# A change to a kernel

A Trainium2 kernel in Tile for eight cores. Each change is traced through the code before it is run; then its result is given, and at the end why.

## The inputs

From the reference program:

~~~python
kernel_name = 'mk_prb_d1_jaxref_r8_7d6433'
~~~

The reference program's inputs, by name, type and shape, before any split over the cores:

~~~text
L0_attn_x: bfloat16 [8, 512, 128]
L0_attn_W_Q: bfloat16 [128, 128]
L0_attn_W_K: bfloat16 [128, 128]
L0_attn_W_V: bfloat16 [128, 128]
L0_attn_W_O: bfloat16 [128, 128]
L0_ffn_Wg: bfloat16 [8, 128]
L0_ffn_W1: bfloat16 [8, 352, 128]
L0_ffn_W2: bfloat16 [8, 128, 352]
L0_ffn_W3: bfloat16 [8, 352, 128]
~~~

## The kernel

This version passes the check below. Lines that stand in the diff are not repeated here, as marked.

~~~python
import math
import numpy as np
from concourse import bass, mybir
from concourse.kernels.custom_comms.mesh import tile_mesh_allgather_device
F32 = mybir.dt.float32
I32 = mybir.dt.int32
BF16 = mybir.dt.bfloat16
AF = mybir.ActivationFunctionType
ALU = mybir.AluOpType
AX = mybir.AxisListType
NT = 4
NH = 16
HD = 8
NG = 4
NE = 8
HID = 352
CAP = 192
CH = [(0, 128), (128, 128), (256, 96)]
ALL8 = ("core_a", "core_b", "hbm")
GROUPS = [list(range(8))]
STAND = 1.3
ISQ = 1.0 / math.sqrt(HD)
def input_shard_spec():
    return {
        "L0_attn_x": (ALL8, None, None),
        "L0_ffn_W1": (ALL8, None, None),
        "L0_ffn_W2": (ALL8, None, None),
        "L0_ffn_W3": (ALL8, None, None),
    }
def rope_table():
    inv = 1.0 / 10000.0 ** (np.arange(0, HD, 2, dtype=np.float32) / HD)
    t = (4 * np.arange(128)[:, None] + np.arange(4)[None, :]).astype(np.float32)
    f = t[:, :, None] * inv[None, None, :].astype(np.float32)
    cos = np.repeat(np.cos(f), 2, axis=-1)
    sin = np.repeat(np.sin(f), 2, axis=-1)
    sin[..., 0::2] *= -1.0
    return np.stack([cos, sin], axis=1).astype(np.float32).reshape(128, 64)
# ... lines 38 to 50 stand in the diff
            return mmp.tile(shape, dt, tag="mm", name=name)
        xt = cp.tile([128, NT, 128], BF16, name="xt")
        nc.sync.dma_start(out=xt[:], in_=x[0].rearrange("(p i) d -> p i d", i=NT))
        wn = cp.tile([128, 4, 128], BF16, name="wn")
        gn = cp.tile([8, 128], BF16, name="gn")
# ... lines 56 to 67 stand in the diff
            nc.sync.dma_start(
                out=en[:, k, 0:2, :], in_=ins[nm][0, 0:256, :].rearrange("(c p) d -> p c d", p=128)
# ... lines 70 to 93 stand in the diff
            out=tri[:], in_=tri[:], compare_op=ALU.is_ge, fill=0.0, base=0,
            pattern=[[1, 128]], channel_multiplier=-1,
        )
        G.affine_select(
# ... lines 98 to 111 stand in the diff
        xT = cp.tile([128, NT, 128], BF16, name="xT")
        S.copy(xT[:], px[:])
        st = cp.tile([128, NT, 6], F32, name="st")
        mv = cp.tile([128, NT, 2], F32, name="mv")
        for i in range(NT):
# ... lines 117 to 194 stand in the diff
            Sn = rtab[:, 1].unsqueeze(2).to_broadcast([128, NT, 8, HD])
            a = wk.tile([128, NT, 8, HD], F32, name="ra")
            b = wk.tile([128, NT, 8, HD], F32, name="rb")
            q = wk.tile([128, NT, 8, HD], F32, name="rq")
            E.tensor_tensor(b[:, :, :, 0::2], P[:, :, :, 1::2], Sn[:, :, :, 0::2], op=ALU.mult)
# ... lines 200 to 391 stand in the diff
                    sc[:, jj, :],
                    lhsT=QT[g][32 * j : 32 * j + 25, 1, kc * 128 : kc * 128 + 128],
# ... lines 394 to 463 stand in the diff
        )
        nc.sync.dma_start(
            out=out[:, :, :].rearrange("b (p i) d -> p b (i d)", i=NT), in_=full[:]
        )
~~~

## The check

Each version is built for the chip and then run in the instruction-level simulator with its race detector on. The run must end, and the outputs must be finite and agree with the reference within bounds. A version can fail by a data race, a semaphore race, a deadlock, NaN or inf, wrong values, a read of memory that it has not written, or a refusal by the build. The simulator fills memory that was never written with NaN and refuses most reads of bytes that still belong to an earlier tile. Tile gives a tile its slot at its first write; tiles of one tag take their slots in the order in which the code first writes them, while other ready work may be reordered; a deadlock over slots is found when the kernel is built.

## Change 1, to the kernel above

~~~diff
--- before.py
+++ after.py
@@ -38,13 +38,15 @@
 def kernel(tc, ins, outs):
     nc = tc.nc
     x, out = ins["L0_attn_x"], outs[0]
+    ET_ = mybir.EngineType
     with (
         tc.sbuf_pool(name="c", bufs=1) as cp,
         tc.sbuf_pool(name="w", bufs=2) as wk,
-        tc.sbuf_pool(name="pt", bufs=3) as ptp,
+        tc.sbuf_pool(name="pt", bufs=5) as ptp,
         tc.psum_pool(name="sc", bufs=2) as scp,
         tc.psum_pool(name="av", bufs=1) as avp,
         tc.psum_pool(name="mm", bufs=3) as mmp,
+        tc.manual_schedule(engines={ET_.PE, ET_.Activation, ET_.DVE, ET_.Pool}),
     ):
         V, G, S, T = nc.vector, nc.gpsimd, nc.scalar, nc.tensor
         def mm(shape, dt, name):
@@ -56,12 +58,11 @@
         tab = cp.tile([128, 2, NT, HD], F32, name="tab")
         nc.scalar.dma_start(out=wn[:, 0, :], in_=ins["L0_attn_W_Q"][:, :])
         nc.sync.dma_start(out=wn[:, 1, :], in_=ins["L0_attn_W_K"][:, :])
-        nc.scalar.dma_start(
+        nc.scalar.dma_start(out=wn[:, 2, :], in_=ins["L0_attn_W_V"][:, :])
+        nc.sync.dma_start(
             out=tab[:].rearrange("p a i d -> p (a i d)"), in_=nc.inline_tensor(rope_table(), name="rope")[:, :]
         )
-        nc.sync.dma_start(out=wn[:, 2, :], in_=ins["L0_attn_W_V"][:, :])
         nc.scalar.dma_start(out=gn[:], in_=ins["L0_ffn_Wg"][:, :])
-        nc.sync.dma_start(out=wn[:, 3, :], in_=ins["L0_attn_W_O"][:, :])
         en = cp.tile([128, 2, 3, 128], BF16, name="en")
         e2 = cp.tile([128, HID], BF16, name="e2")
         for k, nm in enumerate(["L0_ffn_W1", "L0_ffn_W3"]):
@@ -70,24 +71,28 @@
             )
             nc.sync.dma_start(out=en[0:96, k, 2, :], in_=ins[nm][0, 256:352, :])
         nc.sync.dma_start(out=e2[:], in_=ins["L0_ffn_W2"][0])
+        nc.sync.dma_start(out=wn[:, 3, :], in_=ins["L0_attn_W_O"][:, :])
         ident = cp.tile([128, 128], BF16, name="ident")
         G.memset(ident[:], 0.0)
         G.affine_select(
             out=ident[:], in_=ident[:], compare_op=ALU.not_equal, fill=1.0, base=0,
             pattern=[[-1, 128]], channel_multiplier=1,
         )
+        warm = cp.tile([128, 1], F32, name="warm")
+        V.memset(warm[:], 0.0)
+        S.activation(warm[:], warm[:], AF.Exp)
         negones = cp.tile([128, 128], BF16, name="negones")
         V.memset(negones[:], -1.0)
-        ones = cp.tile([128, 128], BF16, name="ones")
-        V.memset(ones[:], 1.0)
         qp = [cp.tile([128, NT, 4, 32], BF16, name=f"qp{g}") for g in range(NG)]
         kp = [cp.tile([128, NT, 4, 32], BF16, name=f"kp{g}") for g in range(NG)]
         QT = [cp.tile([128, 2, 512], BF16, name=f"QT{g}") for g in range(NG)]
-        for g in range(NG):
-            V.memset(qp[g][:, :, :, 24:32], 0.0)
-            V.memset(kp[g][:, :, :, 24:32], -1.0)
-        vaug = cp.tile([128, NT, NH, 9], BF16, name="vaug")
-        V.memset(vaug[:, :, :, 8:9], 1.0)
+        vaug = cp.tile([128, NT, NH, 32], BF16, name="vaug")
+        twice = float(np.frombuffer(np.array([0x3F803F80], np.uint32).tobytes(), np.float32)[0])
+        V.memset(kp[0][:, :, :, 24:32], -1.0)
+        V.memset(qp[0][:, :, :, 24:32], 0.0)
+        V.memset(vaug[:, :, :, 8:32].bitcast(F32), twice)
+        mhalf = cp.tile([128, NT], F32, name="mhalf")
+        G.memset(mhalf[:], -0.5)
         tri = cp.tile([128, 128], BF16, name="tri")
         G.memset(tri[:], 1.0)
         G.affine_select(
@@ -98,14 +103,12 @@
             out=tri[:], in_=tri[:], compare_op=ALU.not_equal, fill=-1024.0, base=0,
             pattern=[[-1, 128]], channel_multiplier=1,
         )
-        iota = cp.tile([128, CAP], F32, name="iota")
-        G.iota(iota[:], pattern=[[1, CAP]], base=0, channel_multiplier=0, allow_small_or_imprecise_dtypes=True)
-        iob = cp.tile([128, CAP], BF16, name="iob")
-        G.tensor_copy(iob[:], iota[:])
-        ET = HID * 2 + 3 * 128
-        mine = cp.tile([128, ET], BF16, name="mine")
-        every = cp.tile([128, NE, ET], BF16, name="every")
-        G.memset(mine[96:128, 2 * HID + 256 :], 0.0)
+        A = scp.tile([128, 2, 512], F32, tag="sc", name="A")
+        B = scp.tile([128, 2, 1024], BF16, tag="sc", name="B")
+        pj0 = A[:, 0, 0:256].rearrange("p (i c) -> p i c", i=NT)
+        wb0 = A[:, 0, 256:320]
+        pV = A[:, 1, :].rearrange("p (i c) -> p i c", i=NT)
+        Av = avp.tile([128, 512], F32, tag="av", name="Av")
         px = mm([128, 4, 128], BF16, "px")
         for i in range(NT):
             T.transpose(px[:, i, :], xt[:, i, :], ident[:])
@@ -117,78 +120,70 @@
             V.bn_stats(st[:, i, :], xt[:, i, :])
         for i in range(NT):
             V.bn_aggr(mv[:, i, :], st[:, i, :])
+        rs = cp.tile([128, NT], F32, name="rs")
+        rs2 = cp.tile([128, NT], F32, name="rs2")
+        rs2b = cp.tile([128, NT, 128], BF16, name="rs2b")
+        nmr = cp.tile([128, NT], F32, name="nmr")
+        G.tensor_scalar(rs2[:], mv[:, :, 1], 1e-5, None, op0=ALU.add)
+        G.tensor_tensor(rs[:], rs2[:], mhalf[:], op=ALU.pow)
+        G.tensor_tensor(rs2[:], rs[:], rs[:], op=ALU.mult)
+        G.tensor_copy(rs2b[:], rs2[:].unsqueeze(2).to_broadcast([128, NT, 128]))
+        G.tensor_tensor(nmr[:], mv[:, :, 0], rs[:], op=ALU.mult)
+        G.tensor_scalar(nmr[:], nmr[:], -1.0, None, op0=ALU.mult)
         WT = cp.tile([128, 392], BF16, name="WT")
-        woT = cp.tile([128, 128], BF16, name="woT")
         w4 = WT[:, 0:256].rearrange("p (g k c) -> p g k c", g=4, k=2)
         pw = mm([128, 2, 128], BF16, "pw")
-        T.transpose(pw[:, 0, :], wn[:, 0, :], ident[:])
-        S.copy(w4[:, :, 0, :], pw[:, 0, :].rearrange("p (g c) -> p g c", g=4))
-        T.transpose(pw[:, 1, :], wn[:, 1, :], ident[:])
-        S.copy(w4[:, :, 1, :], pw[:, 1, :].rearrange("p (g c) -> p g c", g=4))
-        hv = cp.tile([128, NT], F32, name="hv")
-        V.tensor_scalar(hv[:], mv[:, :, 1], 1e-5, None, op0=ALU.add)
-        rs = cp.tile([128, NT], F32, name="rs")
-        V.tensor_scalar(rs[:].bitcast(I32), hv[:].bitcast(I32), -0.5, 1597463007.0, op0=ALU.mult, op1=ALU.add)
-        nw = cp.tile([128, NT], F32, name="nw")
-        for _ in range(3):
-            V.tensor_tensor(nw[:], rs[:], rs[:], op=ALU.mult)
-            V.scalar_tensor_tensor(nw[:], nw[:], -0.5, hv[:], op0=ALU.mult, op1=ALU.mult)
-            V.scalar_tensor_tensor(rs[:], nw[:], 1.5, rs[:], op0=ALU.add, op1=ALU.mult)
+        for k in range(2):
+            T.transpose(pw[:, k, :], wn[:, k, :], ident[:])
+            S.copy(w4[:, :, k, :], pw[:, k, :].rearrange("p (g c) -> p g c", g=4))
+        wvc = cp.tile([128, 128], BF16, name="wvc")
+        wvs = cp.tile([128, 1], F32, name="wvs")
         rtab = cp.tile([128, 2, NT, HD], F32, name="rtab")
+        V.tensor_reduce(wvs[:], wn[:, 2, :], axis=AX.X, op=ALU.add)
+        V.tensor_scalar(wvs[:], wvs[:], 1.0 / 128, None, op0=ALU.mult)
+        V.tensor_scalar(wvc[:], wn[:, 2, :], wvs[:, 0:1], None, op0=ALU.subtract)
         V.tensor_tensor(
             rtab[:], tab[:], rs[:].unsqueeze(1).unsqueeze(3).to_broadcast([128, 2, NT, HD]), op=ALU.mult
         )
-        rs2 = cp.tile([128, NT], F32, name="rs2")
-        V.tensor_tensor(rs2[:], rs[:], rs[:], op=ALU.mult)
-        pjs = [scp.tile([128, 2, 512], F32, tag="sc", name=f"pj{k}") for k in range(2)]
-        pj = [pjs[i // 2][:, i % 2, :] for i in range(NT)]
-        wb = avp.tile([128, 512], F32, tag="av", name="wb")
-        wbs = cp.tile([128, 392], F32, name="wbs")
-        pp = cp.tile([128, NT, 392], F32, name="pp")
-        def project(lo, hi):
-            T.matmul(wb[:, lo:hi], lhsT=negones[:], rhs=WT[:, lo:hi], start=True, stop=True)
-            S.copy(wbs[:, lo:hi], wb[:, lo:hi])
-            for i in range(NT):
-                T.matmul(pj[i][:, lo:hi], lhsT=xT[:, i, :], rhs=WT[:, lo:hi], start=True, stop=True)
-        def centre(lo, hi):
-            for i in range(NT):
-                V.scalar_tensor_tensor(
-                    pp[:, i, lo:hi], wbs[:, lo:hi], mv[:, i, 0:1], pj[i][:, lo:hi], op0=ALU.mult, op1=ALU.add
-                )
-        project(0, 64)
-        centre(0, 64)
-        sq = cp.tile([128, NT, 256], F32, name="sq")
+        wbs = cp.tile([128, 264], F32, name="wbs")
+        pp = cp.tile([128, NT, 264], F32, name="pp")
+        T.matmul(wb0, lhsT=negones[:], rhs=WT[:, 0:64], start=True, stop=True)
+        S.copy(wbs[:, 0:64], wb0)
+        for i in range(NT):
+            T.matmul(pj0[:, i, :], lhsT=xT[:, i, :], rhs=WT[:, 0:64], start=True, stop=True)
+        for i in range(NT):
+            V.scalar_tensor_tensor(
+                pp[:, i, 0:64], wbs[:, 0:64], mv[:, i, 0:1], pj0[:, i, :], op0=ALU.mult, op1=ALU.add
+            )
         nq = cp.tile([128, NT, 32], F32, name="nq")
         nk = cp.tile([128, NG, NT, 4], BF16, name="nk")
         zz_ = cp.tile([128, NT, 16], F32, name="zz_")
         zi = cp.tile([128, NT, 16], I32, name="zi")
-        def square(g, n):
-            S.activation(sq[:, :, g * 64 : (g + n) * 64], pp[:, :, g * 64 : (g + n) * 64], AF.Square)
-        def standin(g, n):
-            V.tensor_reduce(
-                nq[:, :, g * 8 : (g + n) * 8],
-                sq[:, :, g * 64 : (g + n) * 64].rearrange("p i (h d) -> p i h d", d=HD),
-                axis=AX.X, op=ALU.add,
+        def norms(g):
+            sq = wk.tile([128, NT, 8, HD], F32, name="sq")
+            P = pp[:, :, g * 64 : g * 64 + 64].rearrange("p i (h d) -> p i h d", h=8)
+            if g == 0:
+                S.activation(sq[:], P, AF.Square)
+            else:
+                G.tensor_tensor(sq[:], P, P, op=ALU.mult)
+            G.tensor_tensor(sq[:, :, :, 0:4], sq[:, :, :, 0:4], sq[:, :, :, 4:8], op=ALU.add)
+            G.tensor_tensor(sq[:, :, :, 0:2], sq[:, :, :, 0:2], sq[:, :, :, 2:4], op=ALU.add)
+            G.tensor_tensor(nk[:, g], sq[:, :, 4:8, 0], sq[:, :, 4:8, 1], op=ALU.add)
+            o = nq[:, :, g * 8 : g * 8 + 4]
+            G.tensor_tensor(o, sq[:, :, 0:4, 0], sq[:, :, 0:4, 1], op=ALU.add)
+            G.tensor_tensor(o, o, rs2[:].unsqueeze(2).to_broadcast([128, NT, 4]), op=ALU.mult)
+        def ksum(g, ps):
+            for i in range(NT):
+                T.matmul(ps, lhsT=rs2b[:, i, :], rhs=nk[:, g, i, :], start=(i == 0), stop=(i == NT - 1))
+        def standin(g, ps):
+            zs = zz_[:, :, g * 4 : g * 4 + 4]
+            zo = zi[:, :, g * 4 : g * 4 + 4]
+            V.scalar_tensor_tensor(
+                zs, nq[:, :, g * 8 : g * 8 + 4], STAND * STAND / 512,
+                ps.unsqueeze(1).to_broadcast([128, NT, 4]), op0=ALU.mult, op1=ALU.mult,
             )
-            V.tensor_tensor(
-                nq[:, :, g * 8 : (g + n) * 8], nq[:, :, g * 8 : (g + n) * 8],
-                rs2[:].unsqueeze(2).to_broadcast([128, NT, 8 * n]), op=ALU.mult,
-            )
-            ps = mm([128, 16], F32, "ps")
-            for gg in range(g, g + n):
-                V.tensor_copy(nk[:, gg], nq[:, :, gg * 8 + 4 : gg * 8 + 8])
-                for i in range(NT):
-                    T.matmul(
-                        ps[:, gg * 4 : gg * 4 + 4], lhsT=ones[:], rhs=nk[:, gg, i, :], start=(i == 0), stop=(i == NT - 1)
-                    )
-                zs = zz_[:, :, gg * 4 : gg * 4 + 4]
-                V.scalar_tensor_tensor(
-                    zs, nq[:, :, gg * 8 : gg * 8 + 4], STAND * STAND / 512,
-                    ps[:, gg * 4 : gg * 4 + 4].unsqueeze(1).to_broadcast([128, NT, 4]), op0=ALU.mult, op1=ALU.mult,
-                )
-                zo = zi[:, :, gg * 4 : gg * 4 + 4]
-                V.tensor_scalar(zo, zs.bitcast(I32), 0.5, 531919360.0, op0=ALU.mult, op1=ALU.add)
-                V.tensor_copy(qp[gg][:, :, :, 24], zo.bitcast(F32))
+            V.tensor_scalar(zo, zs.bitcast(I32), 0.5, 531919360.0, op0=ALU.mult, op1=ALU.add)
+            V.tensor_copy(qp[g][:, :, :, 24], zo.bitcast(F32))
         def rope(g, E):
             P = pp[:, :, g * 64 : g * 64 + 64].rearrange("p i (h d) -> p i h d", h=8)
             C = rtab[:, 0].unsqueeze(2).to_broadcast([128, NT, 8, HD])
@@ -200,192 +195,215 @@
             E.tensor_tensor(b[:, :, :, 1::2], P[:, :, :, 0::2], Sn[:, :, :, 1::2], op=ALU.mult)
             E.tensor_tensor(a[:], P, C, op=ALU.mult)
             E.tensor_tensor(q[:], a[:], b[:], op=ALU.add)
+            D = S.copy if E is V else G.tensor_copy
+            E.tensor_copy(kp[g][:, :, :, 0:8], q[:, :, 4:8, :])
             E.tensor_copy(qp[g][:, :, :, 0:8], q[:, :, 0:4, :])
-            E.tensor_copy(kp[g][:, :, :, 0:8], q[:, :, 4:8, :])
-            D = S.copy if E is V else G.tensor_copy
+            D(kp[g][:, :, :, 8:16], q[:, :, 4:8, :])
             D(qp[g][:, :, :, 16:24], q[:, :, 0:4, :])
-            D(kp[g][:, :, :, 8:16], q[:, :, 4:8, :])
+            E.tensor_tensor(kp[g][:, :, :, 16:24], q[:, :, 4:8, :], kp[g][:, :, :, 0:8], op=ALU.subtract)
             E.tensor_tensor(qp[g][:, :, :, 8:16], q[:, :, 0:4, :], qp[g][:, :, :, 0:8], op=ALU.subtract)
-            E.tensor_tensor(kp[g][:, :, :, 16:24], q[:, :, 4:8, :], kp[g][:, :, :, 0:8], op=ALU.subtract)
-        def flip(g):
-            pq = mm([128, 2, 512], BF16, "pq")
-            for k, src in ((1, kp[g]), (0, qp[g])):
-                for i in range(NT):
-                    T.transpose(
-                        pq[:, k, i * 128 : i * 128 + 128], src[:, i].rearrange("p j c -> p (j c)"), ident[:]
-                    )
-            if g == 0:
-                S.copy(QT[g][:, 1], pq[:, 1])
-                V.tensor_copy(QT[g][:, 0], pq[:, 0])
-            else:
-                V.tensor_copy(QT[g][:], pq[:])
-        square(0, 1)
+        pqs = {}
+        def flip(g, k):
+            if k == 1:
+                pqs[g] = mm([128, 2, 512], BF16, "pq")
+            for i in range(NT):
+                T.transpose(
+                    pqs[g][:, k, i * 128 : i * 128 + 128],
+                    (qp[g], kp[g])[k][:, i].rearrange("p j c -> p (j c)"), ident[:],
+                )
+        pvT = B[:, 1, 512:640]
+        pgT = B[:, 1, 640:648]
+        norms(0)
+        T.transpose(pvT, wvc[:], ident[:])
+        T.transpose(pgT, gn[:], ident[0:8, 0:8])
+        S.copy(WT[:, 264:392], pvT)
+        S.copy(WT[:, 256:264], pgT)
+        for i in range(NT):
+            T.matmul(pV[:, i, :], lhsT=xT[:, i, :], rhs=WT[:, 264:392], start=True, stop=True)
+        wbr = Av[:, 0:200]
+        T.matmul(wbr, lhsT=negones[:], rhs=WT[:, 64:264], start=True, stop=True)
+        S.copy(wbs[:, 64:264], wbr)
+        rest = []
+        for i in range(NT):
+            if i % 2 == 0:
+                r = mm([128, 2, 200], F32, "rest")
+            rest.append(r[:, i % 2, :])
+            T.matmul(rest[i], lhsT=xT[:, i, :], rhs=WT[:, 64:264], start=True, stop=True)
+        ET = HID * 2 + 3 * 128
+        mine = cp.tile([128, ET], BF16, name="mine")
+        every = cp.tile([128, NE, ET], BF16, name="every")
+        pe = [B[:, 0, 0:384], B[:, 0, 384:768], B[:, 1, 0:384]]
+        for k in range(2):
+            for c, (o, n) in enumerate(CH):
+                T.transpose(pe[k][:, o : o + n], en[0:n, k, c, :], ident[0:n, 0:n])
         rope(0, V)
-        standin(0, 1)
-        flip(0)
-        pv = mm([128, 2, 128], BF16, "pv")
-        T.transpose(pv[:, 0, :], wn[:, 2, :], ident[:])
-        T.transpose(pv[:, 1, 0:8], gn[:], ident[0:8, 0:8])
-        S.copy(WT[:, 264:392], pv[:, 0, :])
-        S.copy(WT[:, 256:264], pv[:, 1, 0:8])
-        project(64, 392)
-        centre(64, 392)
-        square(1, 3)
-        G.tensor_tensor(
-            vaug[:, :, :, 0:8], pp[:, :, 264:392].rearrange("p i (h d) -> p i h d", h=NH),
-            rs[:].unsqueeze(2).unsqueeze(3).to_broadcast([128, NT, NH, 8]), op=ALU.mult,
-        )
+        for k in range(2):
+            S.copy(mine[:, k * HID : k * HID + HID], pe[k][:, 0:HID])
+        ps0 = Av[:, 256:260]
+        ksum(0, ps0)
+        standin(0, ps0)
+        flip(0, 1)
+        flip(0, 0)
+        for i in range(NT):
+            S.mul(vaug[:, i, :, 0:8], pV[:, i, :].rearrange("p (h d) -> p h d", h=NH), rs[:, i : i + 1])
+        S.copy(QT[0][:, 1], pqs[0][:, 1])
+        V.tensor_copy(QT[0][:, 0], pqs[0][:, 0])
+        for c, (o, n) in enumerate(CH):
+            T.transpose(pe[2][0:n, c * 128 : c * 128 + 128], e2[:, o : o + n], ident[:])
+        S.copy(mine[:, 2 * HID : 2 * HID + 256], pe[2][:, 0:256])
+        S.copy(mine[0:96, 2 * HID + 256 :], pe[2][0:96, 256:384])
+        G.memset(mine[96:128, 2 * HID + 256 :], 0.0)
+        tile_mesh_allgather_device(tc, every[:], mine[:], "R p f -> S p R f", replica_groups=GROUPS)
+        for g in range(1, NG):
+            G.memset(qp[g][:, :, :, 24:32], 0.0)
+            G.memset(kp[g][:, :, :, 24:32], -1.0)
+        iota = cp.tile([128, CAP], F32, name="iota")
+        G.iota(iota[:], pattern=[[1, CAP]], base=0, channel_multiplier=0, allow_small_or_imprecise_dtypes=True)
+        iob = cp.tile([128, CAP], BF16, name="iob")
+        G.tensor_copy(iob[:], iota[:])
+        ones = cp.tile([128, 128], BF16, name="ones")
+        G.memset(ones[:], 1.0)
+        xn = cp.tile([128, NT, 128], BF16, name="xn")
+        def centre(lo, hi):
+            for i in range(NT):
+                V.scalar_tensor_tensor(
+                    pp[:, i, lo:hi], wbs[:, lo:hi], mv[:, i, 0:1], rest[i][:, lo - 64 : hi - 64],
+                    op0=ALU.mult, op1=ALU.add,
+                )
         lg = cp.tile([128, NT, NE], F32, name="lg")
-        V.tensor_tensor(lg[:], pp[:, :, 256:264], rs[:].unsqueeze(2).to_broadcast([128, NT, NE]), op=ALU.mult)
-        xn = cp.tile([128, NT, 128], BF16, name="xn")
-        def routing1():
-            for i in range(NT):
-                V.tensor_scalar(
-                    xn[:, i, :], xt[:, i, :], mv[:, i, 0:1], rs[:, i : i + 1], op0=ALU.subtract, op1=ALU.mult
-                )
         m8 = cp.tile([128, NT, 8], F32, name="m8")
         sel = cp.tile([128, NT, NE], BF16, name="sel")
         posf = cp.tile([128, NT, NE], F32, name="posf")
         ex = cp.tile([128, NT, NE], F32, name="ex")
         cwb = cp.tile([128, NT, NE], BF16, name="cwb")
-        def routing2():
+        z1 = cp.tile([128, NT], F32, name="z1")
+        z2 = cp.tile([128, NT], F32, name="z2")
+        pos = {}
+        def route_a():
+            V.tensor_tensor(lg[:], pp[:, :, 256:264], rs[:].unsqueeze(2).to_broadcast([128, NT, NE]), op=ALU.mult)
             for i in range(NT):
                 V.max(m8[:, i, :], lg[:, i, :])
             V.tensor_tensor(sel[:], lg[:], m8[:, :, 1:2].to_broadcast([128, NT, NE]), op=ALU.is_ge)
-            pos = mm([128, NT, NE], F32, "pos")
-            T.matmul(pos[:], lhsT=tri[:], rhs=sel[:], start=True, stop=False, skip_group_check=True)
+            V.tensor_tensor(ex[:], lg[:], m8[:, :, 0:1].to_broadcast([128, NT, NE]), op=ALU.subtract)
+        def route_b():
+            p = pos[0] = mm([128, NT, NE], F32, "pos")
+            T.matmul(p[:], lhsT=tri[:], rhs=sel[:], start=True, stop=False, skip_group_check=True)
             for k in range(1, NT):
                 T.matmul(
-                    pos[:, k:NT, :], lhsT=ones[:], rhs=sel[:, 0 : NT - k, :], start=False, stop=(k == NT - 1),
+                    p[:, k:NT, :], lhsT=ones[:], rhs=sel[:, 0 : NT - k, :], start=False, stop=(k == NT - 1),
                     skip_group_check=True,
                 )
-            V.tensor_scalar(posf[:], pos[:], 1024.0, None, op0=ALU.add)
-            V.tensor_tensor(ex[:], lg[:], m8[:, :, 0:1].to_broadcast([128, NT, NE]), op=ALU.subtract)
             S.activation(ex[:], ex[:], AF.Exp)
-        def routing3():
-            z1 = cp.tile([128, NT], F32, name="z1")
-            z2 = cp.tile([128, NT], F32, name="z2")
+        def route_c():
+            V.tensor_scalar(posf[:], pos[0][:], 1024.0, None, op0=ALU.add)
+        def route_d():
             V.tensor_reduce(z1[:], ex[:], axis=AX.X, op=ALU.add)
             V.tensor_tensor(ex[:], sel[:], ex[:], op=ALU.mult)
             V.tensor_reduce(z2[:], ex[:], axis=AX.X, op=ALU.add)
             V.scalar_tensor_tensor(z2[:], z1[:], 1e-20, z2[:], op0=ALU.mult, op1=ALU.add)
             V.reciprocal(z2[:], z2[:])
             V.tensor_tensor(cwb[:], ex[:], z2[:].unsqueeze(2).to_broadcast([128, NT, NE]), op=ALU.mult)
-        def wo():
-            p = mm([128, 128], BF16, "pwo")
-            T.transpose(p[:], wn[:, 3, :], ident[:])
-            V.tensor_copy(woT[:], p[:])
-        def expert_w(k):
-            def f():
-                pe = mm([128, 3, 128], BF16, "pe")
-                for c, (o, n) in enumerate(CH):
-                    T.transpose(pe[:, c, 0:n], en[0:n, k, c, :], ident[0:n, 0:n])
-                V.tensor_copy(mine[:, k * HID : k * HID + HID], pe[:].rearrange("p c n -> p (c n)")[:, 0:HID])
-            return f
-        def expert_w2():
-            pe = mm([128, 3, 128], BF16, "pe2")
-            for c, (o, n) in enumerate(CH):
-                T.transpose(pe[0:n, c, :], e2[:, o : o + n], ident[:])
-            V.tensor_copy(mine[:, 2 * HID : 2 * HID + 256], pe[:, 0:2, :].rearrange("p c n -> p (c n)"))
-            V.tensor_copy(mine[0:96, 2 * HID + 256 :], pe[0:96, 2, :])
-        def gather():
-            tile_mesh_allgather_device(tc, every[:], mine[:], "R p f -> S p R f", replica_groups=GROUPS)
         oh = cp.tile([128, NT, NE, CAP], BF16, name="oh")
         xe = cp.tile([128, 4, 2, CAP], BF16, name="xe")
         ohT = cp.tile([128, 12, 512], BF16, name="ohT")
         cws = cp.tile([128, 4, 3], F32, name="cws")
         ys = cp.tile([128, 12, 128], BF16, name="ys")
-        acc = cp.tile([128, NT, 128], F32, name="acc")
-        hTs = {}
-        def onehot(e):
-            def f():
-                for i in range(NT):
-                    V.tensor_scalar(oh[:, i, e, :], iob[:], posf[:, i, e : e + 1], None, op0=ALU.is_equal)
-            return f
+        woT = cp.tile([128, 128], BF16, name="woT")
+        hTs, hs, us = {}, {}, {}
+        live = {}
+        def onehot(e, E=None):
+            for i in range(NT):
+                (E or V).tensor_scalar(oh[:, i, e, :], iob[:], posf[:, i, e : e + 1], None, op0=ALU.is_equal)
         def ohp(i, p):
             return oh[:, i, 2 * p : 2 * p + 2, :].rearrange("p e s -> p (e s)")
-        def dispatch(p):
-            def f():
-                px_ = mm([128, 2 * CAP], F32, "pxe")
-                for i in range(NT):
-                    T.matmul(px_[:], lhsT=xn[:, i, :], rhs=ohp(i, p), start=(i == 0), stop=(i == NT - 1))
-                V.tensor_copy(xe[:, p].rearrange("p e s -> p (e s)"), px_[:])
-            return f
-        def weights_of_slots():
-            pc_ = mm([128, 4, 3, 2], F32, "pcw")
-            for p in range(4):
+        def dispatch_a(p):
+            live["d", p] = t = mm([128, 2 * CAP], F32, "pxe")
+            for i in range(NT):
+                T.matmul(t[:], lhsT=xn[:, i, :], rhs=ohp(i, p), start=(i == 0), stop=(i == NT - 1))
+        def dispatch_b(p):
+            V.tensor_copy(xe[:, p].rearrange("p e s -> p (e s)"), live.pop(("d", p))[:])
+        def slotw_a(ps):
+            live["c"] = t = mm([128, 4, 3, 2], F32, "pcw")
+            for p in ps:
                 for c in range(3):
                     for i in range(NT):
                         T.matmul(
-                            pc_[:, p, c, :], lhsT=ohp(i, p)[:, c * 128 : c * 128 + 128],
+                            t[:, p, c, :], lhsT=ohp(i, p)[:, c * 128 : c * 128 + 128],
                             rhs=cwb[:, i, 2 * p : 2 * p + 2], start=(i == 0), stop=(i == NT - 1),
                         )
-            V.tensor_scalar(cws[:, :, 0], pc_[:, :, 0, 0], 0.5, None, op0=ALU.mult)
-            V.tensor_scalar(cws[:, :, 2], pc_[:, :, 2, 1], 0.5, None, op0=ALU.mult)
-            V.tensor_scalar(cws[0:64, :, 1], pc_[0:64, :, 1, 0], 0.5, None, op0=ALU.mult)
-            V.tensor_scalar(cws[64:128, :, 1], pc_[64:128, :, 1, 1], 0.5, None, op0=ALU.mult)
-        def turn(ch0):
-            def f():
-                po_ = mm([128, 2, 4, 128], BF16, "poh")
-                for k in range(2):
-                    ch = ch0 + k
-                    for i in range(NT):
-                        T.transpose(po_[:, k, i, :], ohp(i, ch // 3)[:, (ch % 3) * 128 : (ch % 3) * 128 + 128], ident[:])
-                V.tensor_copy(ohT[:, ch0 : ch0 + 2, :], po_[:].rearrange("p k i t -> p k (i t)"))
-            return f
-        def hidden(e, c):
-            def f():
-                o, n = CH[c]
-                if c == 0:
-                    hTs[e] = wk.tile([128, 3, CAP], BF16, name="hT")
-                h = mm([128, 2, CAP], F32, "h")
-                rhs = xe[:, e // 2, e % 2, :]
-                T.matmul(h[0:n, 0, :], lhsT=every[:, e, o : o + n], rhs=rhs, start=True, stop=True)
-                T.matmul(h[0:n, 1, :], lhsT=every[:, e, HID + o : HID + o + n], rhs=rhs, start=True, stop=True)
-                th = wk.tile([128, CAP], BF16, name="th")
-                u = wk.tile([128, CAP], F32, name="u")
-                S.activation(th[0:n, :], h[0:n, 0, :], AF.Tanh, scale=0.5)
-                V.scalar_tensor_tensor(u[0:n, :], th[0:n, :], 1.0, h[0:n, 0, :], op0=ALU.add, op1=ALU.mult)
-                V.tensor_tensor(hTs[e][0:n, c, :], u[0:n, :], h[0:n, 1, :], op=ALU.mult)
-            return f
-        def second(p):
-            def f():
-                y = mm([128, 3, 128], F32, "y")
-                ha, hb = hTs[2 * p], hTs[2 * p + 1]
-                parts = [
-                    (2 * p, ha, 0, 128, 0, 0),
-                    (2 * p, ha, 128, 64, 1, 0),
-                    (2 * p + 1, hb, 0, 64, 1, 64),
-                    (2 * p + 1, hb, 64, 128, 2, 0),
-                ]
-                for e, h, s0, m, slot, pos0 in parts:
-                    for c, (o, n) in enumerate(CH):
-                        T.matmul(
-                            y[pos0 : pos0 + m, slot, :], lhsT=h[0:n, c, s0 : s0 + m],
-                            rhs=every[0:n, e, 2 * HID + c * 128 : 2 * HID + c * 128 + 128],
-                            start=(c == 0), stop=(c == 2),
-                        )
-                V.tensor_tensor(
-                    ys[:, 3 * p : 3 * p + 3, :], y[:], cws[:, p, :].unsqueeze(2).to_broadcast([128, 3, 128]), op=ALU.mult
+        def slotw_b(ps):
+            t = live.pop("c")
+            r = slice(ps[0], ps[-1] + 1)
+            V.tensor_scalar(cws[:, r, 0], t[:, r, 0, 0], 0.5, None, op0=ALU.mult)
+            V.tensor_scalar(cws[:, r, 2], t[:, r, 2, 1], 0.5, None, op0=ALU.mult)
+            V.tensor_scalar(cws[0:64, r, 1], t[0:64, r, 1, 0], 0.5, None, op0=ALU.mult)
+            V.tensor_scalar(cws[64:128, r, 1], t[64:128, r, 1, 1], 0.5, None, op0=ALU.mult)
+        def turn_a(c0):
+            live["t", c0] = t = mm([128, 2, 4, 128], BF16, "poh")
+            for k in range(2):
+                ch = c0 + k
+                for i in range(NT):
+                    T.transpose(t[:, k, i, :], ohp(i, ch // 3)[:, (ch % 3) * 128 : (ch % 3) * 128 + 128], ident[:])
+        def turn_b(c0):
+            V.tensor_copy(ohT[:, c0 : c0 + 2, :], live.pop(("t", c0))[:].rearrange("p k i t -> p k (i t)"))
+        def wo_a():
+            live["w"] = t = mm([128, 128], BF16, "pwo")
+            T.transpose(t[:], wn[:, 3, :], ident[:])
+        def wo_b():
+            V.tensor_copy(woT[:], live.pop("w")[:])
+        def hid_a(e, c):
+            o, n = CH[c]
+            if c == 0:
+                hTs[e] = wk.tile([128, 3, CAP], BF16, name="hT", bufs=3)
+            h = hs[e, c] = mm([128, 2, CAP], F32, "h")
+            rhs = xe[:, e // 2, e % 2, :]
+            T.matmul(h[0:n, 0, :], lhsT=every[:, e, o : o + n], rhs=rhs, start=True, stop=True)
+            T.matmul(h[0:n, 1, :], lhsT=every[:, e, HID + o : HID + o + n], rhs=rhs, start=True, stop=True)
+        def hid_b(e, c):
+            o, n = CH[c]
+            th = us[e, c] = wk.tile([128, CAP], BF16, name="th", bufs=3)
+            S.activation(th[0:n, :], hs[e, c][0:n, 0, :], AF.Tanh, scale=0.5)
+        def hid_c(e, c):
+            o, n = CH[c]
+            th, h = us.pop((e, c)), hs.pop((e, c))
+            u = wk.tile([128, CAP], F32, name="u")
+            V.scalar_tensor_tensor(u[0:n, :], th[0:n, :], 1.0, h[0:n, 0, :], op0=ALU.add, op1=ALU.mult)
+            V.tensor_tensor(hTs[e][0:n, c, :], u[0:n, :], h[0:n, 1, :], op=ALU.mult)
+        def second_a(p):
+            live["y", p] = y = mm([128, 3, 128], F32, "y")
+            ha, hb = hTs[2 * p], hTs[2 * p + 1]
+            parts = [
+                (2 * p, ha, 0, 128, 0, 0),
+                (2 * p, ha, 128, 64, 1, 0),
+                (2 * p + 1, hb, 0, 64, 1, 64),
+                (2 * p + 1, hb, 64, 128, 2, 0),
+            ]
+            for e, h, s0, m, slot, pos0 in parts:
+                for c, (o, n) in enumerate(CH):
+                    T.matmul(
+                        y[pos0 : pos0 + m, slot, :], lhsT=h[0:n, c, s0 : s0 + m],
+                        rhs=every[0:n, e, 2 * HID + c * 128 : 2 * HID + c * 128 + 128],
+                        start=(c == 0), stop=(c == 2),
+                    )
+        def second_b(p):
+            V.tensor_tensor(
+                ys[:, 3 * p : 3 * p + 3, :], live.pop(("y", p))[:],
+                cws[:, p, :].unsqueeze(2).to_broadcast([128, 3, 128]), op=ALU.mult,
+            )
+        def combine(i, chs):
+            if "o" not in live:
+                live["o"] = mm([128, NT, 128], F32, "po")
+            for ch in chs:
+                T.matmul(
+                    live["o"][:, i, :], lhsT=ohT[:, ch, i * 128 : i * 128 + 128], rhs=ys[:, ch, :],
+                    start=(i == 0 and ch == 0), stop=False, skip_group_check=True,
                 )
-            return f
-        def combine():
-            po_ = mm([128, NT, 128], F32, "pcomb")
-            for i in range(NT):
-                for ch in range(12):
-                    T.matmul(
-                        po_[:, i, :], lhsT=ohT[:, ch, i * 128 : i * 128 + 128], rhs=ys[:, ch, :],
-                        start=(ch == 0), stop=(ch == 11),
-                    )
-            V.tensor_tensor(acc[:], po_[:], xt[:], op=ALU.add)
         ctx = cp.tile([128, NT, 128], BF16, name="ctx")
         steps = [(g, kc, pr) for g in range(NG) for kc in range(NT) for pr in range(2)]
-        scs = {}
-        avs = {}
+        scs, avs, pts, avb, avT = {}, {}, {}, {}, {}
         def scores(s):
             g, kc, pr = steps[s]
-            sc = scp.tile([128, 2, 512], F32, tag="sc", name="sc")
-            scs[s] = sc
+            sc = scs[s] = scp.tile([128, 2, 512], F32, tag="sc", name="sc")
             for jj in range(2):
                 j = pr * 2 + jj
                 T.matmul(
@@ -394,70 +412,120 @@
                     rhs=QT[g][32 * j : 32 * j + 25, 0, :],
                     start=True, stop=True, tile_position=(32 * j, 0),
                 )
-        pts = {}
         def expo(s):
-            pt = ptp.tile([128, 2, 512], BF16, name="pt")
-            pts[s] = pt
+            pt = pts[s] = ptp.tile([128, 2, 512], BF16, name="pt")
             S.activation(pt[:], scs.pop(s)[:], AF.Exp, scale=ISQ)
         def values(s):
-            g, kc, pr = steps[s]
-            if kc == 0 and pr == 0:
+            g, kc, _ = steps[s]
+            if kc == 0:
                 avs[g] = avp.tile([128, 512], F32, tag="av", name="avt")
-            av = avs[g][:, 0:144].rearrange("p (i j d) -> p i j d", i=NT, j=4)
-            pt = pts.pop(s)
-            for jj in range(2):
-                j = pr * 2 + jj
-                for qt in range(NT):
-                    T.matmul(
-                        av[:, qt, j, :], lhsT=pt[:, jj, qt * 128 : qt * 128 + 128], rhs=vaug[:, kc, g * 4 + j, :],
-                        start=(kc == 0 and j == 0 and qt == 0), stop=(kc == NT - 1 and j == 3 and qt == NT - 1),
-                        skip_group_check=True,
-                    )
-            if kc == NT - 1 and pr == 1:
-                rc = wk.tile([128, NT, 4], F32, name="rc")
-                V.reciprocal(rc[:], av[:, :, :, 8])
-                V.tensor_tensor(
-                    ctx[:].rearrange("p i (h d) -> p i h d", h=NH)[:, :, g * 4 : g * 4 + 4, :],
-                    av[:, :, :, 0:8], rc[:].unsqueeze(3).to_broadcast([128, NT, 4, 8]), op=ALU.mult,
+            a, b = pts.pop(s - 1), pts.pop(s)
+            for j in range(4):
+                T.matmul(
+                    avs[g][32 * j : 32 * j + 32, :], lhsT=vaug[:, kc, g * 4 + j, :], rhs=(a, b)[j // 2][:, j % 2, :],
+                    start=(kc == 0), stop=(kc == NT - 1), tile_position=(0, 32 * j), skip_group_check=True,
                 )
-        items = [expert_w(0), expert_w(1), expert_w2, gather, routing1, routing2,
-                 lambda: (standin(1, 3), rope(1, G), flip(1)), routing3]
-        later = {10: lambda: (rope(2, G), flip(2)), 17: lambda: (rope(3, G), flip(3))}
-        for p in range(4):
-            items += [onehot(2 * p), onehot(2 * p + 1), dispatch(p)]
-            if p == 3:
-                items += [weights_of_slots]
-        for p in range(4):
-            for e in (2 * p, 2 * p + 1):
-                items += [hidden(e, c) for c in range(3)]
-            items += [second(p)]
-            items += [turn(ch) for ch in ((0, 2) if p == 0 else (4,) if p == 1 else (6, 8) if p == 2 else (10,))]
-        items += [wo, combine]
+        def norm_a(g):
+            avb[g] = wk.tile([128, NT, 128], BF16, name="avb")
+            V.tensor_copy(avb[g][:].rearrange("p i q -> p (i q)"), avs[g][:])
+        def norm_b(g):
+            avT[g] = mm([128, NT, 4, 32], BF16, "avT")
+            for i in range(NT):
+                T.transpose(avT[g][:, i].rearrange("p j c -> p (j c)"), avb[g][:, i, :], ident[:])
+        def norm_c(g):
+            rc = wk.tile([128, NT, 4], F32, name="rc")
+            V.reciprocal(rc[:], avT[g][:, :, :, 8])
+            V.tensor_tensor(
+                ctx[:].rearrange("p i (h d) -> p i h d", h=NH)[:, :, g * 4 : g * 4 + 4, :],
+                avT[g][:, :, :, 0:8], rc[:].unsqueeze(3).to_broadcast([128, NT, 4, 8]), op=ALU.mult,
+            )
+        plan = {s: [] for s in range(-1, 33)}
+        waiting = []
+        def at(s, f, g=None):
+            plan[s].append((f, g))
+        def run(s):
+            while waiting:
+                waiting.pop(0)()
+            for f, g in plan[s]:
+                if g is None:
+                    f()
+                    continue
+                while len(waiting) >= LIM[0]:
+                    waiting.pop(0)()
+                f()
+                waiting.append(g)
+        LIM = [2]
+        psg = {}
+        def k_a(g):
+            psg[g] = mm([128, 4], F32, "ps")[:]
+            ksum(g, psg[g])
+        def flip_b(g):
+            V.tensor_copy(QT[g][:], pqs[g][:])
+        for i in range(NT):
+            at(-1, lambda i=i: S.activation(
+                xn[:, i, :], xt[:, i, :], AF.Identity, bias=nmr[:, i : i + 1], scale=rs[:, i : i + 1]))
+        at(-1, lambda: centre(64, 128))
+        at(0, lambda: (norms(1), rope(1, G)))
+        at(0, lambda: centre(128, 264))
+        at(1, route_a)
+        at(2, route_b, route_c)
+        at(3, route_d)
+        for g, s in ((1, 3), (2, 10), (3, 18)):
+            if g > 1:
+                at(s - 6, lambda g=g: (norms(g), rope(g, G)))
+            at(s, lambda g=g: k_a(g), lambda g=g: standin(g, psg[g]))
+            at(s + 1, lambda g=g: (flip(g, 1), flip(g, 0)), lambda g=g: flip_b(g))
+        for k in range(6):
+            at(3 + k, lambda k=k: onehot(k))
+        at(13, lambda: (onehot(6, G), onehot(7, G)))
+        for p, s in ((0, 5), (1, 7), (2, 9), (3, 23)):
+            at(s, lambda p=p: dispatch_a(p), lambda p=p: dispatch_b(p))
+        for c0, s in ((0, 6), (2, 8), (4, 10), (6, 11), (8, 24), (10, 25)):
+            at(s, lambda c0=c0: turn_a(c0), lambda c0=c0: turn_b(c0))
+        at(9, lambda: slotw_a([0, 1, 2]), lambda: slotw_b([0, 1, 2]))
+        at(24, lambda: slotw_a([3]), lambda: slotw_b([3]))
+        at(12, wo_a, wo_b)
+        hid = [(e, c) for e in range(NE) for c in range(3)]
+        for k, (e, c) in enumerate(hid):
+            s = 9 + k * 20 // 24
+            at(s, lambda e=e, c=c: hid_a(e, c), lambda e=e, c=c: (hid_b(e, c), hid_c(e, c)))
+            if k % 6 == 5:
+                at(s + 2, lambda p=k // 6: second_a(p), lambda p=k // 6: second_b(p))
+        for g in range(NG - 1):
+            s = g * 8 + 7
+            at(s, lambda g=g: norm_a(g))
+            at(s + 1, lambda g=g: norm_b(g), lambda g=g: norm_c(g))
         scores(0)
         scores(1)
-        n = len(items)
-        done = 0
+        run(-1)
         for s in range(32):
             expo(s)
             if s + 2 < 32:
                 scores(s + 2)
-            values(s)
-            if s in later:
-                later[s]()
-            want = min(n, (s + 1) * n // 30 + 2)
-            while done < want:
-                items[done]()
-                done += 1
+            if s % 2 == 1:
+                values(s)
+            run(s)
+        run(32)
+        while waiting:
+            waiting.pop(0)()
+        g = NG - 1
+        norm_a(g)
+        for i in range(NT):
+            combine(i, range(12))
+        norm_b(g)
+        norm_c(g)
         pc = mm([128, 4, 128], BF16, "pc")
         for i in range(NT):
             T.transpose(pc[:, i, :], ctx[:, i, :], ident[:])
         ctxT = cp.tile([128, NT, 128], BF16, name="ctxT")
         V.tensor_copy(ctxT[:], pc[:])
-        po = mm([128, NT, 128], F32, "po")
-        for i in range(NT):
-            T.matmul(po[:, i, :], lhsT=ctxT[:, i, :], rhs=woT[:], start=True, stop=True)
+        for i in range(NT):
+            T.matmul(
+                live["o"][:, i, :], lhsT=ctxT[:, i, :], rhs=woT[:], start=False, stop=(i == NT - 1),
+                skip_group_check=True,
+            )
         fin = cp.tile([128, NT, 128], BF16, name="fin")
-        V.tensor_tensor(fin[:], po[:], acc[:], op=ALU.add)
+        V.tensor_tensor(fin[:], live["o"][:], xt[:], op=ALU.add)
         full = cp.tile([128, 8, NT * 128], BF16, name="full")
         tile_mesh_allgather_device(
             tc, full[:], fin[:].rearrange("p i d -> p (i d)"), "R p f -> S p R f", replica_groups=GROUPS
~~~

### Trace

1. The hunks in order.
 - Contexts: `pt` 3→5 buffers; `tc.manual_schedule` over PE, Activation, DVE, Pool.
 - DMAs: `wn[:,2]`, `tab`, `wn[:,3]` change queue or place.
 - Constants: `warm`, `mhalf` added; `ones` and the `qp`/`kp` memsets for g≥1 move later, to Pool; `vaug` widens 9→32 columns, its ones written through a float32 view.
 - PSUM: `A` and `B` (tag `sc`, two banks each) and `Av` (tag `av`, one bank) carry the start-up products.
 - Statistics: `rs`, `rs2`, `rs2b`, `nmr` on Pool; V weights centred in `wvc`; `pp`, `wbs` shrink to 264.
 - `norms`/`ksum`/`standin`/`flip` split; experts split into `_a`/`_b` halves driven by `plan` and `waiting`.
 - Attention output transposed: `avs[g]` is [4×32 rows, 512], then `avb`, `avT`.
 - Tail: `combine` and the W_O product share one tile `live["o"]`.

2. PSUM space. `sc` is 2×2 banks (`[128,2,512]` F32 and `[128,2,1024]` BF16 are both 4 KiB), `av` 1, `mm` 3: eight, exactly the banks there are. `[128,2,200]` F32 is 1600 B, one bank. Fits.

3. With four engines held to code order, is there a first write whose slot frees only by an instruction written later? Tag `sc`: `A` and `B` take both slots. `scores(0)` needs every read of `A` written earlier: `S.copy(wbs[:, 0:64], wb0)`, the group-0 `V.scalar_tensor_tensor` over `pj0`, the four `S.mul` over `pV`. `scores(1)` needs the copies of `pvT`, `pgT`, `pe[0..2]`. All stand before the loop. Later `scores(s+2)` follows `expo(s)`. Closed.

4. Tag `av`, one slot. `Av` is read by `S.copy(wbs[:, 64:264], wbr)` and by `standin(0, ps0)`, both before `values(1)`. `avs[1]` is first written by `values(9)`; `norm_a(0)` is in `plan[7]` without a second half, so it is emitted in `run(7)`. `avs[3]` at s=25 follows `norm_a(2)` at 23. Closed.

5. Tag `mm`, three slots. Order: `px`, `pw`, `r0`, `r1`, `pq0`, `pos`, `ps`, and so on. `r1` needs `px` read (`S.copy(xT...)`), `pq0` needs `pw` read; both earlier. `r0` is read before `pos` at s=2: `centre(64,128)` runs at -1 and `centre(128,264)` at 0. `r1` is likewise read before `ps` at 3. In the loop, `while len(waiting) >= LIM[0]` leaves at most one pending tile before a new one, so two are live and the third slot back is always read. At the end `o`, `avT`, `pc` are three. Closed by that line.

6. `hT` with `bufs=3`. Pair 0 ends at k=5, s=9+100//24=13, so `second_a(0)` is at 15. `hid(3,0)` is k=9, s=16, and reuses e=0's slot: read at 15. `hid(5,0)` is k=15, s=21; `second_a(1)` from k=11 (s=18) is at 20. `hid(7,0)` is k=21, s=26; `second_a(2)` from k=17 (s=23) is at 25. Last, k=23 at 28, `second_a(3)` at 30. One step of margin each time; closed. `pt`: two consumed at every odd s, five buffers.

7. Does each planned item find its data?
 - `route_a` at 1 reads `pp[...,256:264]`, centred at 0. `route_c` is flushed at the start of `run(3)`, before `onehot(0)` and after `pos`.
 - `dispatch_a` 0,1,2 at 5,7,9 need one-hots made at 3–4, 5–6, 7–8; pair 3 at 23 needs 13.
 - `turn_a` 2 at 8 needs pair 1 (by 6); 8 and 10 at 24, 25 need pair 3.
 - `hid(6,0)`, k=18, s=24: `dispatch_b(3)` pends from 23 and is flushed first in `run(24)`.
 - `cws` for p=0..2 from 9, for p=3 from 24, before `second_b` reads.
 - `QT[1]`: flip at 4, copy by `run(5)`, `scores(8)` written at 6. `QT[2]`: 11, 12, against 14. `QT[3]`: 19, 20, against 22. All precede.

8. Unwritten bytes. `qp[g]` columns 0:24 come from `rope`, 24:32 from memset, 24 then from `standin`, flushed before `flip`. For g≥1 the Pool memsets stand before `run(-1)`, ahead of the copies. `mine`: 0:704 from `pe[0]`, `pe[1]` (o+n reaches 352); 704:960 and rows 0:96 of the rest from `pe[2]`; rows 96:128 by `G.memset`, all ahead of the gather. `vaug` 0:8 from `S.mul`, 8:32 from memset. `wn[:,3]` is loaded before the loop and read at 12. None missing.

9. The `vaug` ones. Word 0x3F803F80 is two bf16 1.0; passing through a Python float and back to fp32 is exact. Offset 16 B and 48 B runs divide by four, so the view is 12 words. Right value and aligned.

10. `values`: M=32, output rows 32j..32j+31, `start=(kc == 0)` for each j. Does one head's start wipe another's bits? The Trainium skill's PSUM page puts the cleared region at the bank times the quadrants written, and each j owns one quadrant. No wipe. `pts.pop(s-1)` is pr=0 (j 0,1) and `pts.pop(s)` pr=1 (j 2,3), matching `(a, b)[j // 2][:, j % 2, :]`. After the transpose, `avT[..., 8]` is the sum and 0:8 the values of query i·128+p. Consistent with `QT`'s columns.

11. `live["o"]`: start only at `i == 0 and ch == 0`. That clears the whole bank; i=1..3 first write clear columns and overwrite, then add. The W_O matmuls add without start. No other tile shares that bank, and no engine reads it until `fin`. The residual enters once, through `xt`. Sum correct; `skip_group_check` is set on both.

12. Other groups. `ksum(0)` opens at `Av` 256:260 after `wbr` has finished; no matmul interleaves. The two starts inside one `rest` bank clear bits of finished results only. `pj0` and `wb0` are single matmuls. bf16 transposes in `B` never accumulate. Same-bank PE writes and Activation reads lie within one tile, whose dependences are ordered automatically. Closed.

13. Algebra. Subtracting the row mean of W_V equals subtracting the token mean from x; `rs` is then applied per partition and i. `ksum` weights raw squares with `rs2b`, which replaces the earlier pre-scaled squares under `ones`. `rs = (var+1e-5)^-0.5` by `ALU.pow` with `mhalf`. `nmr = -mean*rs` gives `xn = x*rs - mean*rs`. The added bf16 rounding in `avb`, `wvc`, `rs2b` is of order 0.4%, like the existing bf16 operands. No formula changes value materially.

14. Operand legality. Every Pool operand (`sq`, `nk`, `nq`, `rs2`, `oh`, `kp`, `qp`) is SBUF, so the rule that GpSimd cannot touch PSUM is kept. Vector instructions have one PSUM input at most: `ps` with `nq`, `h` with `u` or `th`, `live["o"]` with `xt`. Whether Pool takes `pow` as a tensor operation, the Trainium skill does not say; that stays a small risk. The unseen gather helper's instructions under the manual schedule are another.

15. SBUF: `vaug` grows by about 3 KiB and `pt` by 4 KiB, while the 4 KiB `sq` leaves `cp` for two 1 KiB buffers and `acc` disappears. The visible large tiles are around 100 KiB against roughly 208. No pressure.

16. Weighing. No slot, data or flag fault was found. The riskiest new access is the slot reuse under fixed order, closed by `while len(waiting) >= LIM[0]` and by the read at 15 before `hT`'s reuse at 16. What remains is builder acceptance of `pow` on Pool and the helper under manual order. The forecast is a pass.

Verdict before the run: it passes the check (chance of passing: 83 in 100).

### Result

The version passed the check.

## Why change 1 passed

A near version deadlocked:

~~~text
concourse.bass_interp.DeadlockException: Deadlock detected!
Tile h_611 (needed by I-612, InstMatmult from kernel.py::360) is waiting for a slot of tag 'mm' of pool 'mm' (bufs=3); all of that tag's slots are held by pcw_571, pwo_608, pxe_565.
If the tiles on a line above must be live at the same time, raise bufs= for their tag or give some of them another tag.
Core 0, ins I-613, InstMatmult from kernel.py::361 deadlocked waiting for instruction I-612, InstMatmult from kernel.py::360 to start in instruction I-613
Core 0, ins I-615, InstMatmult from kernel.py::360 deadlocked waiting for instruction I-613, InstMatmult from kernel.py::361 to start in instruction I-615
[cut]
~~~

From that version to this one (the hunks that bear on the fault; one other is left out):

~~~diff
--- before.py
+++ after.py
@@ -441,67 +441,59 @@
             )
         plan = {s: [] for s in range(-1, 33)}
-        def at(s, f, *a):
-            plan[s].append(lambda: f(*a))
-        for i in range(NT):
-            at(-1, lambda i=i: S.activation(
-                xn[:, i, :], xt[:, i, :], AF.Identity, bias=nmr[:, i : i + 1], scale=rs[:, i : i + 1]))
-        at(-1, centre, 64, 128)
-        at(0, norms, 1)
-        at(0, rope, 1, G)
-        at(0, centre, 128, 264)
-        at(1, route_a)
-        at(2, route_b)
-        at(2, route_c)
-        at(3, route_d)
+        waiting = []
+        def at(s, f, g=None):
+            plan[s].append((f, g))
+        def run(s):
+            while waiting:
+                waiting.pop(0)()
+            for f, g in plan[s]:
+                if g is None:
+                    f()
+                    continue
+                while len(waiting) >= LIM[0]:
+                    waiting.pop(0)()
+                f()
+                waiting.append(g)
+        LIM = [2]
         psg = {}
         def k_a(g):
             psg[g] = mm([128, 4], F32, "ps")[:]
             ksum(g, psg[g])
-            flip(g, 1)
-        def k_c(g):
-            flip(g, 0)
-            V.tensor_copy(QT[g][:, 1], pqs[g][:, 1])
+        def flip_b(g):
+            V.tensor_copy(QT[g][:], pqs[g][:])
+        for i in range(NT):
+            at(-1, lambda i=i: S.activation(
+                xn[:, i, :], xt[:, i, :], AF.Identity, bias=nmr[:, i : i + 1], scale=rs[:, i : i + 1]))
+        at(-1, lambda: centre(64, 128))
+        at(0, lambda: (norms(1), rope(1, G)))
+        at(0, lambda: centre(128, 264))
+        at(1, route_a)
+        at(2, route_b, route_c)
+        at(3, route_d)
         for g, s in ((1, 3), (2, 10), (3, 18)):
             if g > 1:
-                at(s - 7, norms, g)
-                at(s - 7, rope, g, G)
-            at(s, k_a, g)
-            at(s, lambda g=g: standin(g, psg[g]))
-            at(s + 1, k_c, g)
-            at(s + 2, lambda g=g: V.tensor_copy(QT[g][:, 0], pqs[g][:, 0]))
-        for k, e in enumerate(range(6)):
-            at(3 + k // 2 * 2 + k % 2, onehot, e)
-        at(12, onehot, 6, G)
-        at(12, onehot, 7, G)
-        for p, s in ((0, 5), (1, 7), (2, 9), (3, 21)):
-            at(s, dispatch_a, p)
-            at(s + 1, dispatch_b, p)
-        for c0, s in ((0, 6), (2, 8), (4, 10), (6, 11), (8, 22), (10, 23)):
-            at(s, turn_a, c0)
-            at(s + 1, turn_b, c0)
-        at(9, slotw_a, [0, 1, 2])
-        at(10, slotw_b, [0, 1, 2])
-        at(23, slotw_a, [3])
-        at(24, slotw_b, [3])
-        at(9, wo_a)
-        at(10, wo_b)
+                at(s - 6, lambda g=g: (norms(g), rope(g, G)))
+            at(s, lambda g=g: k_a(g), lambda g=g: standin(g, psg[g]))
+            at(s + 1, lambda g=g: (flip(g, 1), flip(g, 0)), lambda g=g: flip_b(g))
+        for k in range(6):
+            at(3 + k, lambda k=k: onehot(k))
+        at(13, lambda: (onehot(6, G), onehot(7, G)))
+        for p, s in ((0, 5), (1, 7), (2, 9), (3, 23)):
+            at(s, lambda p=p: dispatch_a(p), lambda p=p: dispatch_b(p))
+        for c0, s in ((0, 6), (2, 8), (4, 10), (6, 11), (8, 24), (10, 25)):
+            at(s, lambda c0=c0: turn_a(c0), lambda c0=c0: turn_b(c0))
+        at(9, lambda: slotw_a([0, 1, 2]), lambda: slotw_b([0, 1, 2]))
+        at(24, lambda: slotw_a([3]), lambda: slotw_b([3]))
+        at(12, wo_a, wo_b)
         hid = [(e, c) for e in range(NE) for c in range(3)]
         for k, (e, c) in enumerate(hid):
             s = 9 + k * 20 // 24
-            at(s, hid_a, e, c)
-            at(s + 1, hid_b, e, c)
-            at(s + 1, hid_c, e, c)
-        first = {p: 9 + (6 * p + 5) * 20 // 24 + 2 for p in range(4)}
-        for p in range(4):
-            at(first[p], second_a, p)
-            at(first[p] + 1, second_b, p)
+            at(s, lambda e=e, c=c: hid_a(e, c), lambda e=e, c=c: (hid_b(e, c), hid_c(e, c)))
+            if k % 6 == 5:
+                at(s + 2, lambda p=k // 6: second_a(p), lambda p=k // 6: second_b(p))
         for g in range(NG - 1):
             s = g * 8 + 7
-            at(s, norm_a, g)
-            at(s + 1, norm_b, g)
-            at(s + 2, norm_c, g)
-        def run(s):
-            for f in plan[s]:
-                f()
+            at(s, lambda g=g: norm_a(g))
+            at(s + 1, lambda g=g: norm_b(g), lambda g=g: norm_c(g))
         scores(0)
         scores(1)
~~~

The place most likely to break is the three-slot `mm` tag once `tc.manual_schedule` fixes the order on PE, Activation, DVE and Pool. A new `mm` tile is then sure of a slot if the reader that frees it stands earlier in the code; a reader written later helps only if nothing ahead of it on its own engine waits, directly or through other engines, for the new tile's write.

The passing version gets this from `run`. Items left in `waiting` are flushed at the start of each step, and `while len(waiting) >= LIM[0]`, with `LIM = [2]`, retires the oldest before a third tile is opened. Each second half, the reader, is thus written before a slot is needed again.

The near version had no such rule. `at(9, slotw_a, [0, 1, 2])`, `at(9, wo_a)` and `dispatch_a` for p=2 at step 9 each opened a tile, while `dispatch_b`, `slotw_b` and `wo_b` stood at step 10. `hid_a(0, 0)`, also at step 9, then asked for a fourth. The three readers run on DVE behind `standin` for g=2, the first DVE work of step 10; it waits for the matmuls of `k_a` for g=2, and these stand behind `hid_a(0, 0)` on PE, so the wait closes on itself. The message names that: `h_611` waits while all slots are held by `pcw_571`, `pwo_608` and `pxe_565`. The rule comes from the code and the message. This version also moves `wo_a, wo_b` to step 12, but the flush rule is what bounds the open tiles.

The trace in hindsight. The forecast was right. Step 5 decided it: it quoted the `LIM[0]` loop and showed that the third tile back is always read before reuse. The near version's message confirms that this was the live risk. Step 15's figure recounts correctly: `vaug` "grows by about 3 KiB" is 4·16·(32−9)·2 = 2944 B, which holds. Step 6's slot reuse recounts correctly: 15 before 16, 20 before 21, 25 before 26. The pass settles step 14's doubts, that Pool `pow` and the gather helper under manual order are accepted by the build; it says nothing of the chip.

To carry over. When a change fixes engine order and splits producers from their readers over shared PSUM slots, count the tiles of one tag open at each step, and check that the freeing reader is written before the next first write.
